# A change to a kernel

A Trainium2 kernel in raw Bass. Each change is traced through the code before it is run; then its result is given, and at the end why.

## The inputs

The reference program's inputs, by name, type and shape:

~~~text
x: float32 [6250, 128]
src: int32 [100000]
dst: int32 [100000]
edge_attr_128: float32 [100000, 128]
edge_type_8: int32 [100000]
L0_gnn_W: float32 [128, 128]
L0_gnn_b: float32 [128]
L0_gnn_We: float32 [128, 128]
L0_gnn_be: float32 [128]
L1_gnn_q_w: float32 [128, 128]
L1_gnn_q_b: float32 [128]
L1_gnn_k_w: float32 [128, 128]
L1_gnn_v_w: float32 [128, 128]
L1_gnn_out_w: float32 [128, 128]
L1_gnn_out_b: float32 [128]
L1_gnn_g1: float32 [128]
L1_gnn_b1: float32 [128]
L1_gnn_lin1_w: float32 [512, 128]
L1_gnn_lin1_b: float32 [512]
L1_gnn_lin2_w: float32 [128, 512]
L1_gnn_lin2_b: float32 [128]
L1_gnn_g2: float32 [128]
L1_gnn_b2: float32 [128]
L2_gnn_W1: float32 [8, 128, 256]
L2_gnn_root1: float32 [128, 256]
L2_gnn_b1: float32 [256]
L2_gnn_W2: float32 [8, 256, 128]
L2_gnn_root2: float32 [256, 128]
L2_gnn_b2: float32 [128]
L3_gnn_Wq: float32 [128, 128]
L3_gnn_bq: float32 [128]
L3_gnn_Wk: float32 [128, 128]
L3_gnn_bk: float32 [128]
L3_gnn_Wv: float32 [128, 128]
L3_gnn_bv: float32 [128]
L3_gnn_Wskip: float32 [128, 128]
L3_gnn_bskip: float32 [128]
L3_gnn_Wgate: float32 [256, 128]
L3_gnn_Wfuse: float32 [128, 128]
~~~

## The kernel

This version passes the check below. Parts that the changes do not touch are left out, as marked.

~~~python
from contextlib import ExitStack
import concourse.bass as bass
from concourse import mybir
P = 128
D = 128
N = 6250
E = 100000
NW = 50
NP = NW * P
REST = N - (N // P) * P
LASTW = N // P
T = 832
# ... lines 13 to 16 left out
HS = 8
S = 16
# ... lines 19 to 32 left out
        self.eng, self.sem, self.n = eng, sem, 0
# ... lines 34 to 50 left out
def windows_of(nc, g, engine, first, count=4, at=TA, top=NW - 1):
# ... lines 52 to 64 left out
class Stage:
# ... lines 66 to 71 left out
    def sb(self, name, shape, dt=F32):
        return self.ctx.enter_context(self.nc.sbuf_tensor(f"{self.name}_{name}", shape, dt))
    def ps(self, name, shape=(P, 512), dt=F32):
        return self.ctx.enter_context(self.nc.psum_tensor(f"{self.name}_{name}", list(shape), dt))
def survey(nc, g, sem, a):
# ... lines 77 to 79 left out
    with Stage(nc, "sv") as st:
# ... lines 81 to 87 left out
        first = st.sb("first", [P, NW + 1])
# ... lines 89 to 99 left out
        pf, ps = st.ps("pf"), st.ps("ps")
# ... lines 101 to 240 left out
def tables(nc, g, sem, a, early, scratch):
# ... lines 242 to 252 left out
    with Stage(nc, "tb") as st:
# ... lines 254 to 263 left out
        ps = st.ps("ps")
# ... lines 265 to 461 left out
def sort_edges(nc, g, sem, src, dst, etype, attr):
    LO, HI = P, NW
    S = 4
    with Stage(nc, "so") as st:
# ... lines 466 to 471 left out
        before = st.sb("before", [EP, EP])
        pay_s, idx_s = st.sb("pay_s", [EP, S, 4], I32), st.sb("idx_s", [EP, S], I32)
        frow = st.sb("frow", [EP, S, D])
        ps, pb = st.ps("ps"), st.ps("pb")
        pld, numbered, counted, mm, placed, staged, passed, out = (
# ... lines 477 to 480 left out
        with nc.Block() as block:
# ... lines 482 to 502 left out
            def _(dve):
                with dve.If(dve.value_load(g.unsorted[0:1, 0:1], min_val=0, max_val=E) > 0):
# ... lines 505 to 511 left out
                    for turn in range(2):
# ... lines 513 to 522 left out
                        first = c.n
# ... lines 524 to 535 left out
                        first = c.n
# ... lines 537 to 545 left out
                        nc.vector.tensor_copy(posi[:, :], pos[:, :]).then_inc(numbered, 1)
# ... lines 547 to 549 left out
                    nc.vector.tensor_copy(posi[:, :].unsqueeze(2), pay[:, :, 3:4]).then_inc(numbered, 1)
# ... lines 551 to 559 left out
            def _(pool):
                with pool.If(pool.value_load(g.unsorted[0:1, 0:1], min_val=0, max_val=E) > 0):
                    nc.gpsimd.iota(pay[:, :, 3:4], [[1, EC], [0, 1]], base=0, channel_multiplier=EC).then_inc(staged, 1)
                    def stage(i, s):
                        nc.gpsimd.tensor_copy(idx_s[:, s:s + 1], posi[:, bass.ds(i * S + s, 1)]).then_inc(staged, 1)
                    for turn in range(2):
                        pool.wait_ge(numbered, turn + 1)
# ... lines 567 to 581 left out
                    pool.wait_ge(numbered, 3)
# ... lines 583 to 593 left out
class Nodes:
    def __init__(self, nc, g, sem, st, name, weights, biases, transposed, scale, queries):
        self.nc, self.g, self.queries, self.scale = nc, g, queries, scale
        self.weights, self.biases, self.transposed = weights, biases, transposed
# ... lines 598 to 603 left out
        (self.ld, self.ready, self.squared, self.rooted, self.scaled, self.normed, self.turned, self.moved, self.projected,
         self.biased, self.queried, self.stored, self.h_kept, self.x_kept, self.dv) = (
            sem(f"{name}_{k}") for k in ("ld", "ready", "squared", "rooted", "scaled", "normed", "turned", "moved",
# ... lines 607 to 614 left out
    def load(self, sp):
        for k in range(3):
            sp.dma_start(self.w[:, k * D:(k + 1) * D], self.weights[k]).then_inc(self.ld, 16)
# ... lines 618 to 660 left out
    def scales(self, dve, k):
        nc = self.nc
        dve.wait_ge(self.rooted, k + 1)
        nc.vector.reciprocal(self.rstd[:, :], self.rstd[:, :]).then_inc(self.scaled, 1)
        dve.wait_ge(self.scaled, 2 * k + 1)
        nc.vector.tensor_tensor(self.shift[:, :], self.less[:, :], self.rstd[:, :], ALU.mult).then_inc(self.scaled, 1)
    def norm(self, act, k, first=False):
        v = self.window(mybir.EngineType.Activation, k)
        act.wait_ge(self.scaled, 2 * k + 2)
# ... lines 670 to 677 left out
    def move(self, act, k):
        act.wait_ge(self.turned, k + 1)
        self.nc.scalar.copy(self.ht[:, :], self.pt[:, 0:D]).then_inc(self.moved, 1)
    def project(self, pe, k, first=False):
# ... lines 682 to 687 left out
    def add_bias(self, dve, k, first=False):
# ... lines 689 to 696 left out
def gather_nodes(nc, g, sem, name, table, index, coef, weights, biases, scale, queries):
    R = 32
    G = 4
    B = 6
    V = 4
    with Stage(nc, name) as st:
        rows = st.sb("rows", [P, R, D])
        sel = st.sb("sel", [P, V, G, P])
        ps = [st.ps(f"ps{b}") for b in range(B)]
        nodes = Nodes(nc, g, sem, st, name, weights, biases, False, scale, queries)
        gathered = [sem(f"{name}_g{r}") for r in range(R // G)]
        sel_made, summed, added = sem(name + "_sel"), sem(name + "_summed"), sem(name + "_added")
        with nc.Block() as block:
            @block.gpsimd
            def _(pool):
                for t in range(MOST):
                    n = t // G
                    if t >= R and t % G == 0:
                        pool.wait_ge(summed, t - R + G)
# ... lines 716 to 730 left out
            def _(act):
                act.wait_ge(nodes.ready, 1)
                for k in range(NW):
                    act.wait_ge(added, min(S * (k + 3) + 12, T))
# ... lines 735 to 738 left out
            def _(pe):
                pe.wait_ge(nodes.ready, 1)
                for t in range(T):
# ... lines 742 to 746 left out
                    if t % 2 == 0 and t >= B:
                        pe.wait_ge(added, t - B + 2)
                    nc.tensor.matmul(ps[t % B][:, 0:D], sel[:, n % V, t % G, :], rows[:, t % R, :],
                                     start=True, stop=True).then_inc(summed, 1)
# ... lines 751 to 758 left out
            def _(dve):
                windows = []
                def make_sel(n):
                    if n >= V:
                        dve.wait_ge(summed, G * (n - V + 1))
                    for s in range(G):
                        t = n * G + s
                        ins = nc.vector.tensor_scalar(sel[:, n % V, s, :], g.iota[:, :], g.dloc[:, t:t + 1],
                                                      coef[:, t:t + 1], ALU.is_equal, ALU.mult)
                    ins.then_inc(sel_made, 1)
                def add(t):
# ... lines 770 to 772 left out
                    if t % 2 == 0:
                        dve.wait_ge(summed, t + 2)
                    if t >= 1:
                        dve.wait_ge(added, t)
                    nc.vector.tensor_tensor(x, x, ps[t % B][:, 0:D], ALU.add).then_inc(added, 1)
# ... lines 778 to 793 left out
def gather_first(nc, g, sem, a, queries, own):
    R = 16
    G = 4
    B = 4
# ... lines 798 to 802 left out
    DVE_, ACT_, SP_ = mybir.EngineType.DVE, mybir.EngineType.Activation, mybir.EngineType.SP
    with Stage(nc, "l0e") as st:
        rows = st.sb("rows", [P, R, 2 * D])
        sel = st.sb("sel", [P, 2, G, P])
        narrow = st.sb("narrow", [P, 2, P, G], BF16)
        numbers, dloc16 = st.sb("numbers", [P, P, G], BF16), st.sb("dloc16", [P, T], BF16)
# ... lines 809 to 811 left out
        deg, both, part, more, has = (st.sb("deg", [P, 1]), st.sb("both", [P, 2]), st.sb("part", [P, 2]), st.sb("more", [P, 1]),
                                      st.sb("has", [P, 1]))
# ... lines 814 to 820 left out
        ps = [st.ps(f"ps{b}") for b in range(B)]
# ... lines 822 to 838 left out
        with nc.Block() as block:
            @block.gpsimd
            def _(pool):
                for t in range(T):
                    if t >= R and t % G == 0:
                        pool.wait_ge(summed, t - R + G)
# ... lines 845 to 847 left out
            def _(sp):
# ... lines 849 to 863 left out
                def steps(features):
                    def rows_of(i):
                        first = windows_of(nc, g, SP_, R * i, R, 0, E - P)
# ... lines 867 to 897 left out
            def _(act):
                def widen(n, b):
                    act.wait_ge(chosen, n + 1)
                    reach(act, summed, G * (n - 1))
                    nc.scalar.copy(sel[:, b, :, :], narrow[:, b, :, :].rearrange("p n t -> p t n")).then_inc(widened, 1)
# ... lines 903 to 915 left out
                def move_sums(k):
                    act.wait_ge(turned0, k + 1)
                    reach(act, multiplied0, k)
                    nc.scalar.copy(zt[:, :, :].rearrange("p k f -> p (k f)"), pzt[:, 0:2 * D]).then_inc(moved0, 1)
# ... lines 920 to 933 left out
                def norm(k):
                    v = window_of(nc, g, ACT_, k)
                    act.wait_ge(scaled, 2 * k + 2)
# ... lines 937 to 940 left out
                def move(k):
# ... lines 942 to 944 left out
                    nc.scalar.copy(ht[:, :], ph[:, 0:D]).then_inc(moved, 1)
# ... lines 946 to 977 left out
            def _(pe):
                def tile(i, r):
# ... lines 980 to 985 left out
                    nc.tensor.matmul(ps[r % B][:, 2 * D:W0], sel[:, r // G % 2, r % G, :], of_rel[:, r // G % 2, r % G, :],
                                     start=True, stop=True).then_inc(summed, 1)
# ... lines 988 to 1035 left out
            def _(dve):
                c = Chain(dve, dv)
                def add(t, s, w):
                    dve.wait_ge(summed, t + 1)
                    reach(dve, added, t)
                    one = acc[:, bass.ds(w * W0, W0)]
                    nc.vector.tensor_tensor(one, one, ps[s][:, 0:W0], ALU.add).then_inc(added, 1)
                def choose(n, b):
# ... lines 1044 to 1048 left out
                    nc.vector.tensor_tensor(
                        of_rel[:, b, :, :], g.rel[:, bass.ds(G * n, G)].unsqueeze(2).broadcast_to([P, G, RELS]),
                        g.iota[:, 0:RELS].unsqueeze(1).broadcast_to([P, G, RELS]), ALU.is_equal).then_inc(chosen, 1)
# ... lines 1052 to 1083 left out
                def scales(k):
                    dve.wait_ge(rooted, k + 1)
                    nc.vector.reciprocal(rstd[:, :], rstd[:, :]).then_inc(scaled, 1)
                    dve.wait_ge(scaled, 2 * k + 1)
                    nc.vector.tensor_tensor(shift[:, :], less[:, :], rstd[:, :], ALU.mult).then_inc(scaled, 1)
# ... lines 1089 to 1123 left out
                nc.vector.tensor_copy(numbers[:, :, :], g.iota[:, :].unsqueeze(2).broadcast_to([P, P, G]))
# ... lines 1125 to 1148 left out
def after_first(nc, g, sem):
    W0 = 2 * D + RELS
    acc3 = g.acc0[:, :].rearrange("p (w f) -> p w f", f=W0)
    with Stage(nc, "l0b") as st:
        pc = st.ps("pc")
# ... lines 1154 to 1172 left out
def attention_edges(nc, g, sem, name, heads, queries, first, acc, aw):
    HD = D // heads
    G = 4
    GS = S // G
    R = 48
    RG = R // G
    V = 4
    own = 2 * heads if first else heads
    with Stage(nc, name) as st:
# ... lines 1182 to 1185 left out
        sel = st.sb("sel", [P, V, G, P])
        ve = st.sb("ve", [P, V, G, aw])
        prod = st.sb("prod", [P, 2, G, D])
        mask = st.sb("mask", [P, 2, 4, P], BF16)
        ends = st.sb("ends", [HS, 2, 2, S])
        scores = st.sb("scores", [P, 2, S * HS])
        both = st.sb("both", [P, 2 * P])
        spread_sb = st.sb("spread", [P, 2, S])
        over = st.sb("over", [HS, T + 1])
        back = st.sb("back", [HS, S])
        mine = st.sb("mine", [P, 2, S])
        carry = st.sb("carry", [P, 2])
        join = st.sb("join", [P, 2, P])
        top = st.sb("top", [P, P])
# ... lines 1200 to 1206 stand in the diff
        factor = st.sb("factor", [P, 2 * HS])
# ... lines 1208 to 1224 stand in the diff
            @block.gpsimd
            def _(pool):
                for t in range(MOST):
                    n = t // G
                    if t >= R and t % G == 0:
                        pool.wait_ge(weighted, n - RG + 1)
                    pool.indirect_dma_start(rows[:, t % R, :], None, g.pair_d,
                                            bass.IndirectOffsetOnAxis(g.src_i[:, t:t + 1], 0)).then_inc(gathered[n % RG], 16)
            @block.sync
            def _(sp):
                for s in range(NS):
# ... lines 1236 to 1240 left out
                    if s >= 2:
                        sp.wait_ge(fell, s - 1)
                        if first:
# ... lines 1244 to 1246 left out
                    sp.dma_start(ends[:, b, :, :], view(g.ends_d.tensor, s * S, [[0, HS], [TA, 2], [1, S]])) \
                        .then_inc(mask_in[b], 16)
            @block.tensor
            def _(pe):
                held = {}
                def look_up(n):
                    if n % GS == 0:
                        held["ws"] = windows_of(nc, g, mybir.EngineType.PE, n * G, S)
                    ws = held["ws"][n % GS * G:n % GS * G + G]
                    pe.wait_ge(widened, n // GS + 1)
                    if n >= 2:
                        pe.wait_ge(used, n - 1)
                    for i in range(G):
                        mm = nc.tensor.matmul(pq[n % 2][:, i * D:(i + 1) * D], wide[:, n // GS % 2, n % GS * G + i, :],
                                              queries[:, bass.ds(ws[i] * D, D)], start=True, stop=True)
                    mm.then_inc(looked, 1)
                def turn_scores(b):
# ... lines 1264 to 1270 stand in the diff
                    pe.wait_ge(spread, b + 1)
                    if b >= 1:
                        pe.wait_ge(carried, 2 * b)
                    nc.tensor.matmul(pb[0:HS, P:P + 2 * S], g.by_head[:, :], spread_sb[:, :, :].rearrange("p k s -> p (k s)"),
                                     start=True, stop=True).then_inc(summarised, 1)
                def hand_back(b):
                    pe.wait_ge(carried, 2 * b + 2)
                    if b >= 1:
                        pe.wait_ge(picked, b)
                    nc.tensor.matmul(pb[:, 160:160 + S], g.of_head[:, :], over[:, b * S:(b + 1) * S], start=True, stop=True)
                    nc.tensor.matmul(pb[:, 160 + S:160 + 2 * S], g.of_head[:, :], back[:, :],
# ... lines 1282 to 1287 stand in the diff
                        mm = nc.tensor.transpose(px[:, 1, :, :].rearrange("p s h -> p (s h)"), mf[:, :], g.ident[:, :])
                    mm.then_inc(ex_turned, 1)
                def spread_alpha(b):
                    pe.wait_ge(diagd, b + 1)
                    if b >= 1:
                        pe.wait_ge(factored, b)
                    nc.tensor.matmul(pb[:, 192:192 + 2 * HS], g.ones[0:HS, :], diag[:, :],
                                     start=True, stop=True).then_inc(alpha_spread, 1)
                def sum_up(t):
                    n = t // G
                    if t % G == 0:
                        pe.wait_ge(weighted, n + 1)
                        pe.wait_ge(beside, n + 1)
                        pe.wait_ge(sel_made, n + 1)
                    if t >= 6 and t % 2 == 0:
                        pe.wait_ge(added, t - 4)
                    nc.tensor.matmul(slot(t), sel[:, n % V, t % G, :], ve[:, n % V, t % G, :],
                                     start=True, stop=True).then_inc(summed, 1)
# ... lines 1306 to 1308 left out
                for s in range(NS + 2):
# ... lines 1310 to 1313 left out
                    if s < NS:
                        look_up(GS * s + 2)
# ... lines 1316 to 1320 left out
                    if s < NS:
                        look_up(GS * s + 3)
# ... lines 1323 to 1325 left out
                    if s < NS - 1:
                        look_up(GS * s + 4)
                        look_up(GS * s + 5)
# ... lines 1329 to 1337 left out
            def _(act):
                def widen(s):
                    act.wait_ge(selt_made, s + 1)
                    if s >= 2:
                        act.wait_ge(looked, GS * (s - 1))
                    nc.scalar.copy(wide[:, s % 2, :, :], selt[:, s % 2, :, :]).then_inc(widened, 1)
                def exps(b):
                    act.wait_ge(fell, b + 1)
                    if b >= 1:
                        act.wait_ge(diagd, b)
                    nc.scalar.activation(alpha[:, :], fall[:, :], ACT.Exp).then_inc(alphad, 1)
                    act.wait_ge(shifted, b + 1)
                    if b >= 1:
                        act.wait_ge(ex_turned, b)
                    nc.scalar.activation(ex[:, :], low[:, :], ACT.Exp).then_inc(expd, 1)
                    act.wait_ge(alphad, b + 1)
# ... lines 1354 to 1377 stand in the diff
                widen(1)
                for b in range(NS):
# ... lines 1380 to 1386 stand in the diff
            def _(dve):
                windows = {}
                def make_selt(s):
                    dve.wait_ge(local_in[s % 2], 16 * (s // 2 + 1))
                    if s >= 2:
                        dve.wait_ge(widened, s - 1)
                    nc.vector.tensor_scalar(selt[:, s % 2, :, :].rearrange("p s e -> p (s e)"), local[:, s % 2, :],
                                            g.tile_f[:, 0:1], None, ALU.is_equal).then_inc(selt_made, 1)
# ... lines 1395 to 1401 stand in the diff
                    r = n % RG * G
                    dve.wait_ge(gathered[n % RG], 16 * (G * (n // RG) + min(G, MOST - n * G)))
                    dve.wait_ge(looked, n + 1)
                    if n >= 2:
                        dve.wait_ge(reduced, n - 1)
                    nc.vector.tensor_tensor(prod[:, n % 2, :, :], pq[n % 2][:, :].rearrange("p (s f) -> p s f", f=D),
                                            rows[:, r:r + G, D:], ALU.mult).then_inc(used, 1)
                def reduce(n):
                    s, j = n // GS, n % GS
# ... lines 1411 to 1413 left out
                    to = scores[:, s % 2, j * G * HS:(j + 1) * G * HS].rearrange("p (s h) -> p s h", h=HS)[:, :, 0:heads]
                    nc.vector.tensor_reduce(to, prod[:, n % 2, :, :].rearrange("p s (h d) -> p s h d", h=heads),
                                            X, ALU.add).then_inc(reduced, 1)
                def scan_forward(b):
# ... lines 1418 to 1421 left out
                    nc.vector.tensor_tensor_scan(both[:, 0:P], mask[:, b % 2, 0, :], pb[:, 0:P], FAR,
                                                 ALU.add, ALU.max).then_inc(scanned, 1)
                def scan_back(b):
                    nc.vector.tensor_tensor_scan(both[:, 2 * P - 1:P - 1:-1], mask[:, b % 2, 1, ::-1], pb[:, P - 1::-1], FAR,
                                                 ALU.add, ALU.max).then_inc(scanned, 1)
                def spread_ends(b):
# ... lines 1428 to 1430 left out
                    nc.vector.tensor_tensor(spread_sb[:, :, :], g.by_tile[:, :].unsqueeze(1).broadcast_to([P, 2, S]),
                                            both[:, P - 1:P + 1].unsqueeze(2).broadcast_to([P, 2, S]),
                                            ALU.mult).then_inc(spread, 1)
                def scan_carries(b):
# ... lines 1435 to 1438 left out
                    nc.vector.tensor_tensor_scan(over[:, b * S + 1:(b + 1) * S + 1], ends[:, b % 2, 0, :], pb[0:HS, P:P + S],
                                                 over[:, b * S:b * S + 1], ALU.add, ALU.max).then_inc(carried, 1)
                    nc.vector.tensor_tensor_scan(back[:, S - 2::-1], ends[:, b % 2, 1, S - 1:0:-1],
                                                 pb[0:HS, P + 2 * S - 1:P + S:-1], FAR, ALU.add, ALU.max).then_inc(carried, 1)
                def pick(b):
# ... lines 1444 to 1446 left out
                    nc.vector.tensor_tensor(mine[:, :, :], pb[:, 160:160 + 2 * S].rearrange("p (k s) -> p k s", k=2),
                                            g.by_tile[:, :].unsqueeze(1).broadcast_to([P, 2, S]), ALU.mult).then_inc(picked, 1)
# ... lines 1449 to 1460 left out
                def take_top(b):
                    dve.wait_ge(joined, 2 * b + 2)
                    if b >= 1:
                        dve.wait_ge(shifted, b)
                        dve.wait_ge(fell, b)
                        if first:
                            dve.wait_ge(firsts, b)
                    nc.vector.tensor_tensor(top[:, :], join[:, 0, :], join[:, 1, :], ALU.max).then_inc(topped, 1)
                def shift(b):
                    dve.wait_ge(topped, b + 1)
                    if b >= 1:
                        dve.wait_ge(alphad, b)
                        dve.wait_ge(expd, b)
                        if first:
                            dve.wait_ge(ex_turned, b)
                    nc.vector.scalar_tensor_tensor(fall[:, :], mask[0:HS, b % 2, 2, 0:1], over[:, b * S:b * S + 1],
                                                   top[0:HS, 0:1], ALU.add, ALU.subtract).then_inc(fell, 1)
                    nc.vector.tensor_tensor(low[:, :], pb[:, 0:P], top[:, :], ALU.subtract).then_inc(shifted, 1)
                    if first:
                        nc.vector.scalar_tensor_tensor(mf[:, :], mask[:, b % 2, 0, :], -1.0, top[:, :],
# ... lines 1481 to 1487 stand in the diff
                                            ALU.mult, ALU.add).then_inc(factored, 1)
                def scale_lead(b):
                    ws = windows_of(nc, g, mybir.EngineType.DVE, b * S)
                    windows.update({b * S + i: ws[i] for i in range(G)})
                    dve.wait_ge(factored, b + 1)
                    if b >= 1:
                        dve.wait_ge(added, S * b)
                    part = acc[:, bass.ds(ws[0] * aw, D)].rearrange("p (h d) -> p h d", h=heads)
                    nc.vector.tensor_tensor(part, part, factor[:, 0:heads].unsqueeze(2).broadcast_to([P, heads, HD]),
                                            ALU.mult).then_inc(scaled, 1)
                    part = acc[:, bass.ds(ws[0] * aw + D, own)]
# ... lines 1499 to 1510 stand in the diff
                        ws = windows_of(nc, g, mybir.EngineType.DVE, t)
                        windows.update({t + i: ws[i] for i in range(G)})
                    w = windows.pop(t)
                    dve.wait_ge(summed, t // 2 * 2 + 2)
                    if t % S == 0:
                        dve.wait_ge(scaled, 2 * (t // S) + 2)
                    if t >= 1:
# ... lines 1518 to 1523 stand in the diff
                nc.vector.memset(diag[:, :], 0.0)
                nc.vector.memset(acc[:, :], 0.0).then_inc(set_up, 1)
                make_selt(0)
                for s in range(NS + 2):
                    b, z = s - 1, s - 2
                    has_a, has_b, has_z = s < NS, 0 <= b < NS, z >= 0
                    if has_a:
                        product(GS * s)
                    if has_b:
                        scan_forward(b)
                    if has_z:
                        add(S * z + 8)
                    if has_b:
                        scan_back(b)
                    if has_z:
                        add(S * z + 9)
                    if has_a:
                        reduce(GS * s)
                    if has_b:
                        spread_ends(b)
                        make_sel(GS * b)
# ... lines 1545 to 1548 left out
                    if has_a:
                        product(GS * s + 1)
                    if has_z:
                        add(S * z + 11)
                    if has_b:
                        scan_carries(b)
                        make_sel(GS * b + 1)
                    if has_a:
                        reduce(GS * s + 1)
                    if has_z:
                        add(S * z + 12)
                    if has_a:
                        product(GS * s + 2)
# ... lines 1562 to 1565 left out
                    if has_b:
                        pick_sum(b)
                        make_sel(GS * b + 2)
                    if has_a:
                        reduce(GS * s + 2)
# ... lines 1571 to 1574 left out
                    if has_a:
                        product(GS * s + 3)
# ... lines 1577 to 1580 left out
                    if has_b:
                        shift(b)
                        make_sel(GS * b + 3)
                    if has_a:
                        reduce(GS * s + 3)
                    if has_b:
                        make_factor(b)
                        weigh(GS * b)
                        scale_lead(b)
                        weigh(GS * b + 1)
                        add(S * b)
                    if has_b:
                        add(S * b + 1)
                        weigh(GS * b + 2)
                        add(S * b + 2)
                        weigh(GS * b + 3)
                        for k in range(3, 8):
                            add(S * b + k)
def layer1(nc, g, sem, a, queries, own):
# ... lines 1600 to 1602 left out
    G = 4
# ... lines 1604 to 1608 left out
    with Stage(nc, "l1") as st:
        with Stage(nc, "l1acc") as sacc:
# ... lines 1611 to 1615 left out
            with Stage(nc, "l1d") as sd:
# ... lines 1617 to 1629 left out
                ps = [sd.ps(f"ps{b}") for b in range(8)]
                pt, po, pw = ps[0:2], ps[2:4], ps[4:7]
                pz, pf = ps[0:RZ], ps[RZ:8]
# ... lines 1633 to 1635 left out
                (dv, ready, expd, coefs, weighted, summed, wt, wc, turned, moved, mixed, taken, spread, rooted, scaled,
                 x1_ready, hidden, biased, leaked, fused, added, last_scaled, normed, back, left) = (
                    sem("l1d_" + k) for k in (
                        "dv", "ready", "exp", "coefs", "weighted", "summed", "wt", "wc", "turned", "moved", "mixed",
# ... lines 1640 to 1652 left out
                with nc.Block() as block:
# ... lines 1654 to 1671 left out
                    def _(pool):
                        pool.wait_ge(coefs, 1)
                        for k in range(NG):
                            lo, hi = of_group(k)
                            pool.wait_ge(v_in[part_of(k)], 16)
                            nc.gpsimd.tensor_tensor(by_head(v3, lo, hi), by_head(v3, lo, hi), per_head(own3, lo, hi),
                                                    ALU.mult).then_inc(weighted, 1)
                    @block.scalar
                    def _(act):
# ... lines 1681 to 1685 left out
                        nc.scalar.copy(ow[:, :], pw[0][:, 0:D]).then_inc(wc, 1)
                        for k in range(NG):
# ... lines 1688 to 1690 left out
                            nc.scalar.copy(zt[:, k % 2, 0:cols(k)[1]], pt[k % 2][:, 0:cols(k)[1]]).then_inc(moved, 1)
                        act.wait_ge(wt, 2)
                        nc.scalar.copy(w1[:, :, :].rearrange("p k f -> p (k f)"), pw[1][:, :]).then_inc(wc, 1)
                        act.wait_ge(wt, 3)
                        nc.scalar.copy(w2[:, :, :].rearrange("p k f -> p (k f)"), pw[2][:, :]).then_inc(wc, 1)
# ... lines 1696 to 1713 left out
                    def _(pe):
                        pe.wait_ge(ob_in, 32)
                        nc.tensor.transpose(pw[0][:, 0:D], oraw[:, :], g.ident[:, :]).then_inc(wt, 1)
                        def turn(k):
                            lo, hi = of_group(k)
                            pe.wait_ge(summed, k + 1)
# ... lines 1720 to 1724 left out
                        def mix(k):
                            pe.wait_ge(moved, k + 1)
                            if k >= 2:
                                pe.wait_ge(taken, k - 1)
# ... lines 1729 to 1751 left out
                        def narrow(i):
                            if i >= 2:
                                pe.wait_ge(added, i - 1)
# ... lines 1755 to 1761 left out
                        pe.wait_ge(taken, NG)
# ... lines 1763 to 1778 left out
                    def _(dve):
# ... lines 1780 to 1799 left out
                        def add_own(k):
                            lo, hi = of_group(k)
                            dve.wait_ge(dv, at[k])
                            dve.wait_ge(weighted, k + 1)
                            nc.vector.tensor_tensor(acc3[:, lo:hi, 0:D], acc3[:, lo:hi, 0:D], v3[:, lo:hi, :],
                                                    ALU.add).then_inc(summed, 1)
                        def leave(k):
                            dve.wait_ge(mixed, k + 1)
                            dve.wait_ge(h_in[part_of(k)], 16)
                            nc.vector.scalar_tensor_tensor(yt[:, cols(k)[0]], po[k % 2][:, 0:cols(k)[1]], ob[:, 0:1],
                                                           yt[:, cols(k)[0]], ALU.add, ALU.add).then_inc(taken, 1)
                        def count(part, k, lo, hi, sem_, need):
                            dve.wait_ge(sem_, need)
                            ins = nc.vector.bn_stats(part[:, k, :], yt[:, lo:min(hi, N)])
                            ins.then_inc(dv, 1)
# ... lines 1815 to 1840 left out
                        def widen_in(i):
                            if i >= 3:
                                dve.wait_ge(added, i - 2)
# ... lines 1844 to 1851 left out
                        def add_in(i):
                            dve.wait_ge(fused, i + 1)
                            dve.wait_ge(x1_ready, i + 1)
                            nc.vector.scalar_tensor_tensor(yt[:, i * CH:(i + 1) * CH], pf[i % 2][:, 0:CH], vec[:, 2:3],
                                                           x1[:, i % 3, :], ALU.add, ALU.add).then_inc(added, 1)
# ... lines 1857 to 1874 left out
def gather_relations(nc, g, sem, name, table, index, width, acc, a):
    R = 16
    G = 4
    B = 5
    LAG = 3
    K3 = 3 * RELS
    with Stage(nc, name) as st:
        rows = st.sb("rows", [P, R, width])
        sel = st.sb("sel", [P, 2, G, P])
# ... lines 1884 to 1888 left out
        ps = [st.ps(f"ps{b}") for b in range(B)]
# ... lines 1890 to 1897 left out
        dv, split, selt_made, counted, marked, weighed, coef_made, sel_made, summed, added = (
            sem(f"{name}_{k}") for k in ("dv", "split", "selt", "counted", "marked", "weighed", "coef", "sel", "summed",
                                         "added"))
        ld, picked, turned, moved, rooted, mult, taken, biased, rtaken = (
            sem(f"{name}_{k}") for k in ("ld", "picked", "turned", "moved", "rooted", "mult", "taken", "biased", "rtaken"))
        stored = [sem(f"{name}_stored{b}") for b in range(2)]
        with nc.Block() as block:
            @block.gpsimd
            def _(pool):
                for t in range(MOST):
                    if t >= R and t % G == 0:
                        pool.wait_ge(summed, t - R + G)
# ... lines 1910 to 1912 left out
            def _(sp):
                def store(k):
                    v = window_of(nc, g, mybir.EngineType.SP, k)
                    sp.wait_ge(taken, 2 * k + 2)
# ... lines 1917 to 1935 left out
            def _(act):
                for k in range(NW):
                    v = window_of(nc, g, mybir.EngineType.Activation, k)
                    act.wait_ge(added, tiles_before(k))
# ... lines 1940 to 1945 left out
                    nc.scalar.copy(ht[:, k % 2, :], pt[:, 0:HID]).then_inc(moved, 1)
                    if k >= 2:
                        act.wait_ge(stored[k % 2], 16 * (k // 2))
                    for b in range(2):
                        act.wait_ge(mult, 2 * k + b + 1)
                        nc.scalar.copy(msg[:, k % 2, b * 512:(b + 1) * 512], pm[:, :]).then_inc(taken, 1)
            @block.tensor
            def _(pe):
# ... lines 1954 to 1978 left out
                def multiply(k, b):
                    pe.wait_ge(taken, 2 * k + b)
# ... lines 1981 to 1987 left out
                for t in range(T):
# ... lines 1989 to 1991 left out
                    if t >= B:
                        pe.wait_ge(added, t - B + 1)
                    if t < MOST:
                        pe.wait_ge(gathered[t % R], 16 * (t // R + 1))
                    nc.tensor.matmul(ps[t % B][:, 0:width], sel[:, t // G % 2, t % G, :], rows[:, t % R, :],
                                     start=True, stop=True).then_inc(summed, 1)
# ... lines 1998 to 2015 left out
            def _(dve):
# ... lines 2017 to 2023 left out
                def mark(s):
                    if s >= 1:
                        dve.wait_ge(weighed, s)
                    nc.vector.tensor_tensor(of_rel[:, :, :],
                                            g.rel[:, s * S:(s + 1) * S].unsqueeze(2).broadcast_to([P, S, K3]),
                                            g.third[:, :, :].rearrange("p k r -> p (k r)").unsqueeze(1)
                                            .broadcast_to([P, S, K3]), ALU.is_equal).then_inc(marked, 1)
# ... lines 2031 to 2040 left out
                def add(t, w):
                    dve.wait_ge(summed, t + 1)
                    if t >= 1:
                        dve.wait_ge(added, t)
                    part = acc[:, bass.ds(w * width, width)]
                    nc.vector.tensor_tensor(part, part, ps[t % B][:, 0:width], ALU.add).then_inc(added, 1)
# ... lines 2047 to 2066 left out
                for n in range(T // G):
# ... lines 2068 to 2070 left out
                    if n >= 2:
                        dve.wait_ge(summed, (n - 1) * G)
                    if q == 0:
                        dve.wait_ge(coef_made, s + 1)
                    for j in range(G):
                        t = n * G + j
                        ins = nc.vector.tensor_scalar(sel[:, n % 2, j, :], g.iota[:, :], g.dloc[:, t:t + 1],
                                                      g.coef[:, t:t + 1], ALU.is_equal, ALU.mult)
                        if j == G - 1:
                            ins.then_inc(sel_made, 1)
# ... lines 2081 to 2099 left out
def layer2(nc, g, sem, a):
    with Stage(nc, "l2") as st:
        acc = st.sb("acc", [P, NW * HID])
        with Stage(nc, "l2a") as s1:
# ... lines 2104 to 2115 left out
            (ld, dv, meaned, squared, evened, rooted, scaled, normed, turned, moved, mult, tk_a, tk_d, added, taken) = (
                sem("l2a_" + k) for k in ("ld", "dv", "meaned", "squared", "evened", "rooted", "scaled", "normed", "turned",
                                          "moved", "mult", "tka", "tkd", "added", "taken"))
            stored = [sem(f"l2a_stored{b}") for b in range(2)]
            with nc.Block() as block:
# ... lines 2121 to 2132 left out
                def _(act):
# ... lines 2134 to 2143 left out
                    def norm(v):
                        act.wait_ge(scaled, v // W + 1)
                        nc.scalar.activation(g.h[:, v * D:(v + 1) * D], g.x[:, v * D:(v + 1) * D], ACT.Relu,
                                             bias=shift[:, v:v + 1], scale=rstd[:, v:v + 1]).then_inc(normed, 1)
                    def move(v):
# ... lines 2149 to 2151 left out
                        nc.scalar.copy(ht[:, v % 2, :], pt[v % 2][:, 0:D]).then_inc(moved, 1)
# ... lines 2153 to 2160 left out
                    for v in range(NW):
# ... lines 2162 to 2165 left out
                        for b in range(2):
                            act.wait_ge(mult, 4 * v + b + 1)
                            nc.scalar.copy(msg[:, v % 2, b * 512:(b + 1) * 512], pm[:, b, :]).then_inc(tk_a, 1)
# ... lines 2169 to 2175 left out
                def _(pe):
# ... lines 2177 to 2183 left out
                    for v in range(NW):
# ... lines 2185 to 2187 left out
                        if v >= 1:
                            pe.wait_ge(added, v)
                        nc.tensor.matmul(pr[:, 0:HID], ht[:, v % 2, :], root[:, :], start=True, stop=True).then_inc(taken, 1)
# ... lines 2191 to 2196 left out
                def _(dve):
# ... lines 2198 to 2206 left out
                    def scales(k):
# ... lines 2208 to 2210 left out
                        nc.vector.tensor_tensor(shift[:, ks], less[:, ks], rstd[:, ks], ALU.mult).then_inc(scaled, 1)
# ... lines 2212 to 2235 left out
def layer3(nc, g, sem, a, out):
    H = 2
    AW = D + H
    with Stage(nc, "l3") as st:
# ... lines 2240 to 2248 left out
        with Stage(nc, "l3o") as so:
# ... lines 2250 to 2258 left out
            px = [so.ps(f"px{b}") for b in range(3)]
            pg = [so.ps(f"pg{b}") for b in range(3)]
            ld, dv, halved, scaled, turned, moved, mixed, biased, gated, acted, apart, weighed, joined, summed, sent = (
# ... lines 2262 to 2398 left out
def gnn_stack(nc, a, out):
    with ExitStack() as ctx:
        sem = Semaphores(nc)
        def sb(name, shape, dt=F32):
            return ctx.enter_context(nc.sbuf_tensor(name, shape, dt))
        g = Held()
        g.iota_i, g.tile_i = sb("iota_i", [P, P], I32), sb("tile_i", [P, TB], I32)
        g.iota, g.tile_f = sb("iota", [P, P]), sb("tile_f", [P, TB])
# ... lines 2407 to 2439 left out
        first = middle.enter_context(Stage(nc, "l1t"))
# ... lines 2441 to 2474 left out
~~~

## The check

Each version is built for the chip and then run in the instruction-level simulator with its race detector on. The run must end, and the outputs must be finite and agree with the reference within bounds. A version can fail by a data race, a semaphore race, a deadlock, NaN or inf, wrong values, a read of memory that it has not written, or a refusal by the build. The simulator fills memory that was never written with NaN and refuses most reads of bytes that still belong to an earlier tile.

## Change 1, to the kernel above

~~~diff
--- before.py
+++ after.py
@@ -1200,7 +1200,6 @@
         low = st.sb("low", [P, P])
         ex = st.sb("ex", [P, P])
         mf = st.sb("mf", [P, P])
-        weights = st.sb("weights", [P, 2, 2, S, HS])
         fall = st.sb("fall", [HS, 1])
         alpha = st.sb("alpha", [HS, 1])
         diag = st.sb("diag", [HS, 2 * HS])
@@ -1208,17 +1207,19 @@
         pq = [st.ps(f"pq{b}") for b in range(2)]
         pb = st.ps("pb")
         ps = [st.ps(f"ps{b}") for b in range(3)]
-        px = pb[:, 2 * P:4 * P].rearrange("p (k s h) -> p k s h", k=2, h=HS)
+        pw = st.ps("pw")
+        px = pw[:, 0:2 * P].rearrange("p (k s h) -> p k s h", k=2, h=HS)
+        numbers = pw[:, 2 * P:3 * P]
         gathered = [sem(f"{name}_g{r}") for r in range(RG)]
         local_in = [sem(f"{name}_local{b}") for b in range(2)]
         mask_in = [sem(f"{name}_mask{b}") for b in range(2)]
         (set_up, selt_made, widened, looked, used, reduced, sel_made, scores_turned, scanned, spread, summarised, carried,
          handed, picked, picked_sum, joined, topped, fell, shifted, firsts, expd, alphad, diagd, ex_turned, alpha_spread,
-         factored, scaled, weighted, beside, summed, added, taken) = (
+         factored, scaled, weighted, beside, summed, added) = (
             sem(f"{name}_{k}") for k in (
                 "set_up", "selt", "widened", "looked", "used", "reduced", "sel", "scturn", "scanned", "spread", "summar",
                 "carried", "handed", "picked", "picksum", "joined", "topped", "fell", "shifted", "firsts", "expd", "alphad",
-                "diagd", "exturn", "alspread", "factored", "scaled", "weighted", "beside", "summed", "added", "taken"))
+                "diagd", "exturn", "alspread", "factored", "scaled", "weighted", "beside", "summed", "added"))
         def slot(t):
             return ps[t // 2 % 3][:, t % 2 * aw:(t % 2 + 1) * aw]
         with nc.Block() as block:
@@ -1264,7 +1265,6 @@
                     pe.wait_ge(reduced, GS * (b + 1))
                     if b >= 1:
                         pe.wait_ge(shifted, b)
-                        pe.wait_ge(taken, b)
                         pe.wait_ge(factored, b)
                     nc.tensor.transpose(pb[:, 0:P], scores[:, b % 2, :], g.ident[:, :]).then_inc(scores_turned, 1)
                 def summarise(b):
@@ -1282,6 +1282,9 @@
                                      start=True, stop=True).then_inc(handed, 1)
                 def turn_weights(b):
                     pe.wait_ge(expd, b + 1)
+                    if b >= 1:
+                        pe.wait_ge(weighted, GS * b)
+                        pe.wait_ge(beside, GS * b)
                     mm = nc.tensor.transpose(px[:, 0, :, :].rearrange("p s h -> p (s h)"), ex[:, :], g.ident[:, :])
                     if first:
                         pe.wait_ge(firsts, b + 1)
@@ -1354,24 +1357,17 @@
                     if b >= 1:
                         act.wait_ge(alpha_spread, b)
                     nc.scalar.activation(diag[:, 0:HS], g.ident[0:HS, 0:HS], ACT.Copy, scale=alpha[:, 0:1]).then_inc(diagd, 1)
-                def take_weights(b):
-                    act.wait_ge(ex_turned, b + 1)
-                    if b >= 2:
-                        act.wait_ge(weighted, GS * (b - 1))
-                        act.wait_ge(beside, GS * (b - 1))
-                    kinds = 2 if first else 1
-                    nc.scalar.copy(weights[:, b % 2, 0:kinds, :, :], px[:, 0:kinds, :, :]).then_inc(taken, 1)
                 def put_beside(n):
                     b = n // GS
-                    act.wait_ge(taken, b + 1)
+                    act.wait_ge(ex_turned, b + 1)
                     if n >= V:
                         act.wait_ge(summed, G * (n - V + 1))
                     k = n % GS * G
                     if first:
                         ins = nc.scalar.copy(ve[:, n % V, :, D:].rearrange("p i (k h) -> p i k h", k=2),
-                                             weights[:, b % 2, :, k:k + G, :].rearrange("p k i h -> p i k h"))
+                                             px[:, :, k:k + G, :].rearrange("p k i h -> p i k h"))
                     else:
-                        ins = nc.scalar.copy(ve[:, n % V, :, D:], weights[:, b % 2, 0, k:k + G, 0:heads])
+                        ins = nc.scalar.copy(ve[:, n % V, :, D:], px[:, 0, k:k + G, 0:heads])
                     ins.then_inc(beside, 1)
                 act.wait_ge(set_up, 1)
                 widen(0)
@@ -1380,7 +1376,6 @@
                     if b + 2 < NS:
                         widen(b + 2)
                     exps(b)
-                    take_weights(b)
                     for j in range(GS):
                         put_beside(GS * b + j)
             @block.vector
@@ -1395,7 +1390,7 @@
                 def make_sel(n):
                     if n >= V:
                         dve.wait_ge(summed, G * (n - V + 1))
-                    nc.vector.tensor_tensor(sel[:, n % V, :, :], g.iota[:, :].unsqueeze(1).broadcast_to([P, G, P]),
+                    nc.vector.tensor_tensor(sel[:, n % V, :, :], numbers.unsqueeze(1).broadcast_to([P, G, P]),
                                             g.dloc[:, n * G:(n + 1) * G].unsqueeze(2).broadcast_to([P, G, P]),
                                             ALU.is_equal).then_inc(sel_made, 1)
                 def product(n):
@@ -1481,7 +1476,6 @@
                                                        ALU.is_lt, ALU.mult).then_inc(firsts, 1)
                 def make_factor(b):
                     dve.wait_ge(alpha_spread, b + 1)
-                    dve.wait_ge(taken, b + 1)
                     if b >= 1:
                         dve.wait_ge(scaled, 2 * b)
                     nc.vector.tensor_scalar(factor[:, :], pb[:, 192:192 + 2 * HS], g.lead[:, b:b + 1], g.rest[:, b:b + 1],
@@ -1499,12 +1493,12 @@
                     nc.vector.tensor_tensor(part, part, factor[:, 0:own], ALU.mult).then_inc(scaled, 1)
                 def weigh(n):
                     k, r = n % GS * G, n % RG * G
-                    dve.wait_ge(taken, n // GS + 1)
+                    dve.wait_ge(ex_turned, n // GS + 1)
                     if n >= V:
                         dve.wait_ge(summed, G * (n - V + 1))
                     nc.vector.tensor_tensor(ve[:, n % V, :, 0:D].rearrange("p s (h d) -> p s h d", h=heads),
                                             rows[:, r:r + G, 0:D].rearrange("p s (h d) -> p s h d", h=heads),
-                                            weights[:, n // GS % 2, 0, k:k + G, 0:heads].unsqueeze(3).broadcast_to([P, G, heads, HD]),
+                                            px[:, 0, k:k + G, 0:heads].unsqueeze(3).broadcast_to([P, G, heads, HD]),
                                             ALU.mult).then_inc(weighted, 1)
                 def add(t):
                     if t not in windows:
@@ -1518,6 +1512,7 @@
                         dve.wait_ge(added, t)
                     part = acc[:, bass.ds(w * aw, aw)]
                     nc.vector.tensor_tensor(part, part, slot(t), ALU.add).then_inc(added, 1)
+                nc.vector.tensor_copy(numbers, g.iota[:, :])
                 nc.vector.memset(over[:, 0:1], FAR)
                 nc.vector.memset(back[:, :], FAR)
                 nc.vector.memset(scores[:, :, :], 0.0)
~~~

### Trace

1. Hunks in order.
 - SBUF `weights` [P,2,2,S,HS] goes.
 - New PSUM tensor `pw`. `px` moves from `pb` columns 256:512 to `pw` columns 0:256; `numbers` is `pw` columns 256:384. Semaphore `taken` goes.
 - The turn of scores loses `wait_ge(taken, b)`.
 - `turn_weights` gains waits on `weighted` and `beside` at `GS * b`.
 - `take_weights` and its call go. `put_beside` waits on `ex_turned` and reads `px`.
 - `make_sel` reads `numbers` in place of `g.iota`.
 - `make_factor` loses its `taken` wait. `weigh` waits on `ex_turned` and reads `px`.
 - DVE writes `numbers` once, before its memsets.

2. Space and shapes. A [128,512] fp32 tensor is one 2 KiB bank. The printed banks are `pq` 2, `pb` 1, `ps` 3, `pw` 1, so 7 of 8. Lines 1182-1185 are left out and are not guessed at. SBUF shrinks by 2*2*16*8*4 = 2048 bytes per partition. `px` is 2*16*8 = 256 columns; `numbers` takes 128 more, ending at 384, inside the bank. Columns of `px` and `numbers` are disjoint.

3. Operand legality. `make_sel` has one PSUM tensor (`numbers`) and one SBUF tensor (`g.dloc`). `weigh` has `rows` in SBUF and `px` in PSUM. The Trainium skill's PSUM page allows one PSUM tensor input per VectorE instruction, and both keep to it. ScalarE may read PSUM. GpSimd touches none of `pw`. The write of `numbers` is fp32 from DVE, a legal 4-byte write.

4. Is `numbers` written before its first read? `tensor_copy(numbers, g.iota[:, :])` stands before `memset(acc...).then_inc(set_up, 1)`. ACT waits `set_up` before `widen(0)`, PE waits `widened`, and DVE's `product(0)` waits `looked` 1. The first `make_sel(0)` is at s=1, after that chain. The bytes are written and visible.

5. Do the transposes destroy `numbers`? The transposes are fp32 and write 128 columns each, at 0:128 and 128:256. A cleared written-bit changes no data, and `numbers` is only read by DVE afterwards. Its values survive.

6. Lifetime of `px`. At b=0 the transpose waits `expd` 1, then DVE and ACT wait `ex_turned` 1. At b=1 PE waits `weighted` 4 and `beside` 4, exactly the four reads on each engine of block 0. At b=NS-1 the count is 4*(NS-1), again all earlier reads. No byte of `px` is overwritten early.

7. Can the new waits deadlock? `turn_weights(b)` already needs `expd` b+1, which needs `shifted` b+1. DVE reaches `shift(b)` in trip s=b+1, after trip s=b ended with `weigh(4b-1)`, so `weighted` 4b is already on the way. ACT reaches `exps(b)` after `put_beside(4b-1)`, so `beside` 4b is too. The new waits therefore add no edge back to PE. At b=5: `weighted` 20 is reached by `weigh(19)` in trip s=5, before `shift(5)` in s=6. No cycle comes from them.

8. Waits lost with `taken`. ACT no longer reads `pb` at all. `turn_scores(b)` still waits `shifted` b and `factored` b, from DVE readers of `pb`. `make_factor` waits `alpha_spread` b+1, and PE's next score write waits `factored`. Dropping `taken` on `pb` leaves its bank without an ACT party, so that loss is harmless.

9. Who uses bank `pw`, though? PE writes it in `turn_weights`, ACT reads it in `put_beside`, and DVE reads it in `weigh` and in every `make_sel`. The skill's PSUM page says two engines on one bank and quadrant at the same time collide, even at different columns, reads against reads included. All accesses span 128 partitions, so all four quadrants are shared. Order is needed between each pair.

10. PE write against `make_sel`. In trip s=1, b=0, DVE issues `shift(0)`, then `make_sel(3)`, `reduce(3)`, `make_factor(0)`. PE issues `transpose(px[:, 0...], ex, ...)` after `pe.wait_ge(expd, 1)`. `expd` 1 follows `shifted` 1, which is incremented before `make_sel(3)` runs. Does anything make PE wait for `make_sel(3)`? At b=0 the new waits are skipped by `if b >= 1`. `sel_made` is waited only in `sum_up`, for use of `sel`. Conversely, `make_sel(3)` waits nothing, since 3 < V. The pair is unordered.

11. Is the overlap likely as well as allowed? `make_sel(3)` streams G*P = 512 elements from PSUM at 1 per cycle, over 530 ns at 0.96 GHz. ACT's `ex` activation over 128 elements takes roughly 300 ns from `shifted`, and the transpose follows if PE is free. It can well fall inside the `make_sel` stream.

12. A middle trip, b=5. The transpose waits `expd` 6, `weighted` 20, `beside` 20. `make_sel(23)` comes after `shift(5)` on DVE and waits `summed` 80. None names `sel_made` 24 before the transpose. The same gap recurs in every block, the last included.

13. ACT against DVE. `put_beside(0)` and `weigh(0)` both wait `ex_turned` 1 and nothing between them; each reads `px` columns of the same bank. For n≥4 both wait the same `summed` value. Formerly both read SBUF `weights`, and `make_factor` waited `taken` so that its `pb` read stood apart from ACT's. Now no such fence exists. The last `put_beside` of a block is likewise unordered against the next trip's first `make_sel`.

14. Weighing. Bytes, values, legality and waits hold. The fault is the shared bank `pw`: step 10 gives a PE write against a DVE read with no ordering in either direction from block 0, and step 13 gives ACT and DVE reads released together. A race detector that covers PSUM banks should stop at the first of these, before any output is compared. The residual doubt is whether it tracks different columns of one bank. The forecast is a data race in the form of a PSUM bank conflict.

Verdict before the run: it fails with a data race (chance of passing: 7 in 100).

### Result

The version failed with a data race.

~~~text
PsumBankConflict: PSUM bank conflict (core 0): PE WRITE(l1te_pw) and the earlier DVE READ(l1te_pw) both use PSUM bank 6, partitions 0-31, and nothing orders them: the earlier instruction is DVE instruction #2353 and engine PE is only synchronized with DVE instructions through #2351.
Prior Instruction I-25963 : DVE TensorTensor out=[dt.float32@l1te_sel_set+1536:[[2048, 128], [1, 512]]] in=[dt.float32@l1te_pw_set+256:[[512, 128], [0, 4], [1, 128]], dt.float32@dloc_set+12:[[896, 128], [1, 4], [0, 128]]] op=AluOpType.is_equal  update:S[l1te_sel]++1
Current Instruction I-14095 :  PE Matmult wait:S[l1te_expd]>=1 out=[dt.float32@l1te_pw_set:[[512, 128], [1, 128]]] in=[dt.float32@ident_set:[[128, 128], [1, 128]], dt.float32@l1te_ex_set:[[128, 128], [1, 128]]] start_tensor_calc=True stop_tensor_calc=True is_transpose=True tile_size=(128, 128) tile_position=(0, 0) 
~~~

## Trying a fix

Step 10 found this: the PE transpose after `expd` 1 meets `make_sel(3)`, DVE #2353, on bank 6, with PE synchronized only through #2351. `numbers` needs a bank of its own; step 13's `put_beside` and `weigh` reads of `px` need mutual ordering.

~~~diff
--- before.py
+++ after.py
@@ -1210,5 +1210,6 @@
         pw = st.ps("pw")
         px = pw[:, 0:2 * P].rearrange("p (k s h) -> p k s h", k=2, h=HS)
-        numbers = pw[:, 2 * P:3 * P]
+        pn = st.ps("pn")
+        numbers = pn[:, 0:P]
         gathered = [sem(f"{name}_g{r}") for r in range(RG)]
         local_in = [sem(f"{name}_local{b}") for b in range(2)]
@@ -1361,4 +1362,5 @@
                     b = n // GS
                     act.wait_ge(ex_turned, b + 1)
+                    act.wait_ge(weighted, n + 1)
                     if n >= V:
                         act.wait_ge(summed, G * (n - V + 1))
@@ -1495,4 +1497,6 @@
                     k, r = n % GS * G, n % RG * G
                     dve.wait_ge(ex_turned, n // GS + 1)
+                    if n >= 1:
+                        dve.wait_ge(beside, n)
                     if n >= V:
                         dve.wait_ge(summed, G * (n - V + 1))
~~~

Only DVE then touches the bank of `numbers`. On `pw`, reads alternate `weigh(n)`, `put_beside(n)`, `weigh(n+1)`, and PE waits for all of a block's reads. `put_beside(n)` needs the same `summed` count as `weigh(n)`, and `exps(b)` is finished before `make_factor(b)`, so no cycle appears. The risk is the eighth bank: the printed tensors fill 0 to 6, but an outer stage might hold bank 7, likely not. Another hidden conflict is less likely. Chance of passing: 86 in 100.

The patched version passed the check.

The pass confirms that the three hunks together satisfy the check; the patched version was not run on a chip. The bank for `numbers` cures the reported pair. The waits on `weighted` and `beside` close step 13's gap between `put_beside` and `weigh`, but no run tested them alone, nor reported that gap. Given up are an eighth bank and any overlap of `put_beside` with `weigh`. Reading `g.iota` again in `make_sel` would also separate the reported pair.

## Why change 1 failed

The deciding rule is in the Trainium skill's PSUM page: two engines on one bank and quadrant at the same time collide at any columns, so the two accesses need an order. Before the change `make_sel` read `g.iota` in SBUF, so it could not meet a transpose in any PSUM bank. A chip is exposed too: an actual overlap raises `PSUM_COLLISION` and can corrupt the read (not run).

The trace in hindsight. The forecast before the run was right, and step 10 decided it. One detail there is false: "`make_sel(3)`, `reduce(3)`". In trip s=1 the call `reduce(GS * s + 3)` is `reduce(7)`. The conclusion stands. Step 7 has a slip as well: trip s=b does not end with `weigh(4b-1)`, since `for k in range(3, 8)` issues five adds after it. `shift(b)` still comes later, so its conclusion stands too.

Step 14's doubt about different columns is settled: columns 0:128 against 256:384 were flagged.

Step 13's ACT and DVE reads of `px` were unordered by the code, but the message does not report them. The patched version keeps both reads and orders them: `put_beside(n)` waits `weighted` n+1, and `weigh(n)` waits `beside` n from n=1 on. Step 13's last pair, `put_beside` against `make_sel`, no longer shares a bank.

To carry over. When a constant operand moves into spare columns of a shared PSUM bank, check each of its readers against every other engine's access to that bank, the first block included, where `if b >= 1` skips the waits.
